# Moving the output clamp from GpSimd to the Vector engine, and staging each batch's U slice in a static GpSimd buffer

A Trainium2 kernel in raw Bass, reviewed for correctness before it was run.

## The reference

~~~python
import numpy as np
import jax
import jax.numpy as jnp
def _softmax(x, axis=-1):
    return jax.nn.softmax(x, axis=axis)
def _gelu(x):
    return jax.nn.gelu(x, approximate=True)
def _silu(x):
    return jax.nn.silu(x)
def _sigmoid(x):
    return jax.nn.sigmoid(x)
def _layernorm(x, axis=-1, eps=1e-05):
    m = jnp.mean(x, axis=axis, keepdims=True)
    v = jnp.var(x, axis=axis, keepdims=True)
    return (x - m) / jnp.sqrt(v + eps)
def _scatter_add(tgt, idx, src, axis=0):
    return tgt.at[idx].add(src)
def _segment_sum(src, seg, n):
    return jax.ops.segment_sum(src, seg, n)
kernel_name = 'mk_cond_resid_d2_seqx_r2_2ab1ba'
def setup_inputs(seed: int=0):
    np.random.seed(seed)
    _w = jnp.asarray
    def _rec_inputs():
        import jax
        import jax.numpy as jnp
        _rk = jax.random.key(seed)
        x = -0.000125 + 0.9999 * jax.random.normal(jax.random.fold_in(_rk, 1), (16, 512, 512), jnp.float32)
        _lenS = 512 - jax.random.randint(jax.random.fold_in(_rk, 7), (16,), 0, max(1, 512 // 4) + 1, jnp.int32)
        _lenS2 = 512 - jax.random.randint(jax.random.fold_in(_rk, 8), (16,), 0, max(1, 512 // 4) + 1, jnp.int32)
        cond_512 = 0.00782532 + 1.00527 * jax.random.normal(jax.random.fold_in(_rk, 11), (16, 256), jnp.float32)
        return (x, cond_512)
    x, cond_512 = _rec_inputs()
    def _L0_cond_setup():
        import jax, jax.numpy as jnp
        import numpy as np
        IN_DIM = 512
        OUT_DIM = 512
        MU_DIM = 256
        K = 30
        key = jax.random.key(seed)
        k1, k2, k3, k4, k5 = jax.random.split(key, 5)
        B, S = (16, 1024)
        x = jax.random.normal(k1, (B, S, IN_DIM), dtype=jnp.float32)
        mu = jax.random.normal(k2, (B, MU_DIM), dtype=jnp.float32)
        W_dec = jax.random.normal(k3, (MU_DIM, (IN_DIM + 1) * K), dtype=jnp.float32) / np.sqrt(MU_DIM)
        b_dec = jax.random.normal(k4, ((IN_DIM + 1) * K,), dtype=jnp.float32) * 0.01
        V = jax.random.normal(k5, (K, OUT_DIM), dtype=jnp.float32) / np.sqrt(K)
        return {'x': x, 'mu': mu, 'W_dec': W_dec, 'b_dec': b_dec, 'V': V}
    _L0_cond_all = _L0_cond_setup()
    _L0_cond_in = {k: v for k, v in _L0_cond_all.items() if k in ('W_dec', 'b_dec', 'V')}
    del _L0_cond_all
    def _L1_cond_setup():
        import jax, jax.numpy as jnp
        import numpy as np
        W_DIM = 256
        CLAMP = 256.0
        key = jax.random.key(seed)
        ks = jax.random.split(key, 6)
        B, L, C = (8, 4096, 512)
        return {'x': jax.random.normal(ks[0], (B, L, C), dtype=jnp.float32), 'w': jax.random.normal(ks[1], (B, W_DIM), dtype=jnp.float32), 'weight': jax.random.normal(ks[2], (C, C), dtype=jnp.float32), 'bias': jax.random.normal(ks[3], (C,), dtype=jnp.float32), 'affine_w': jax.random.normal(ks[4], (C, W_DIM), dtype=jnp.float32), 'affine_b': jnp.ones((C,), dtype=jnp.float32)}
    _L1_cond_all = _L1_cond_setup()
    _L1_cond_in = {k: v for k, v in _L1_cond_all.items() if k in ('weight', 'bias', 'affine_w', 'affine_b')}
    del _L1_cond_all
    return {'x': x, 'cond_512': cond_512, 'L0_cond_W_dec': _L0_cond_in['W_dec'], 'L0_cond_b_dec': _L0_cond_in['b_dec'], 'L0_cond_V': _L0_cond_in['V'], 'L1_cond_weight': _L1_cond_in['weight'], 'L1_cond_bias': _L1_cond_in['bias'], 'L1_cond_affine_w': _L1_cond_in['affine_w'], 'L1_cond_affine_b': _L1_cond_in['affine_b']}
def reference(x, cond_512, L0_cond_W_dec, L0_cond_b_dec, L0_cond_V, L1_cond_weight, L1_cond_bias, L1_cond_affine_w, L1_cond_affine_b):
    import jax
    import jax.numpy as jnp
    def _L0_cond_ref(x, mu, W_dec, b_dec, V):
        import jax, jax.numpy as jnp
        import numpy as np
        IN_DIM = 512
        OUT_DIM = 512
        MU_DIM = 256
        K = 30
        B = mu.shape[0]
        U = (mu @ W_dec + b_dec).reshape(B, IN_DIM + 1, K)
        param = jnp.einsum('bik,kj->bij', U, V)
        weight = param[:, :-1, :]
        bias = param[:, -1, :]
        out = jnp.einsum('bsd,bde->bse', x, weight)
        out = out + bias[:, None, :]
        return out
    def _L1_cond_ref(x, w, weight, bias, affine_w, affine_b):
        import jax, jax.numpy as jnp
        import numpy as np
        W_DIM = 256
        CLAMP = 256.0
        B, L, C = x.shape
        gain = 1.0 / np.sqrt(W_DIM).astype(np.float32)
        styles = w @ (affine_w * gain).T + affine_b
        ws = weight[None, :, :] * styles[:, None, :]
        dcoefs = jax.lax.rsqrt(jnp.sum(ws * ws, axis=2) + 1e-08)
        xm = x * styles[:, None, :]
        y = jnp.einsum('blc,oc->blo', xm, weight)
        y = y * dcoefs[:, None, :]
        y = jnp.clip(y + bias, -CLAMP, CLAMP)
        return y
    x = x + _L0_cond_ref(x, cond_512, L0_cond_W_dec, L0_cond_b_dec, L0_cond_V)
    x = x + _L1_cond_ref(x, cond_512, L1_cond_weight, L1_cond_bias, L1_cond_affine_w, L1_cond_affine_b)
    return x
_drawn_inputs = setup_inputs
def setup_inputs(seed=0):
    import zlib
    import numpy as np
    out = dict(_drawn_inputs(seed))
    spreads = {'L1_cond_affine_b': (1.0, 0.2)}
    factors = {'L0_cond_b_dec': 5.667}
    for name, (base, spread) in spreads.items():
        noise = np.random.default_rng([zlib.crc32(name.encode()), seed]).standard_normal(out[name].shape)
        drawn = base * np.exp(spread * noise) if base else spread * noise
        out[name] = jnp.asarray(drawn.astype(out[name].dtype))
    for name, factor in factors.items():
        out[name] = (out[name] * factor).astype(out[name].dtype)
    return out
~~~

## The kernel before

This version passed the check below.

~~~python
from contextlib import ExitStack
import concourse.bass as bass
from concourse import mybir
fp32 = mybir.dt.float32
fp32r = mybir.dt.float32r
ALU = mybir.AluOpType
ACT = mybir.ActivationFunctionType
P = 128
def build(nc, x, cond, w_dec, b_dec, v_mat, weight, bias, affine_w, affine_b, out):
    B, S, C = x.shape
    MU = cond.shape[1]
    K = v_mat.shape[0]
    CT, TT, MT = C // P, S // P, MU // P
    GR = P // 4
    CLAMP = 256.0
    EPS = 1e-8
    GAIN = 1.0 / MU ** 0.5
    TILE_COLS = P * K
    NT = CT
    TB = 4
    LAG = 2
    ctx = ExitStack()
    with ctx:
        def sb(name, shape, dt=fp32):
            return ctx.enter_context(nc.sbuf_tensor(name, shape, dt))
        def pb(name, shape):
            return ctx.enter_context(nc.psum_tensor(name, shape, fp32))
        def sem(name):
            return ctx.enter_context(nc.semaphore(name))
        ident = sb("ident", [P, P])
        cond_rows = sb("cond_rows", [B, MU])
        vec_rows = sb("vec_rows", [2 * CT, P])
        cond_vec = sb("cond_vec", [P, MT * B + 2 * CT])
        cond_t = cond_vec[:, 0:MT * B].rearrange("p (m b) -> p m b", m=MT)
        affb_col = cond_vec[:, MT * B:MT * B + CT]
        bias_col = cond_vec[:, MT * B + CT:MT * B + 2 * CT]
        dec = [sb(f"dec{n}", [P, MT, TILE_COLS]) for n in range(2)]
        dec_last = sb("dec_last", [P, MT, K])
        dec_last4 = sb("dec_last4", [P, MT, 4, GR])
        bdec_col = sb("bdec_col", [P, CT, K])
        bdec_last = sb("bdec_last", [P, 1])
        u_all = sb("u_all", [P, B, CT, GR])
        u_stat = [sb(f"u_stat{n}", [P, CT, 4, GR], fp32r) for n in range(2)]
        v_raw = sb("v_raw", [P, C])
        v_stat = sb("v_stat", [P, C], fp32r)
        w_hi = sb("w_hi", [P, CT, C], fp32r)
        w_lo = sb("w_lo", [P, CT, C], fp32r)
        style_sq = sb("style_sq", [P, CT, B])
        var = sb("var", [P, CT, B])
        inv = sb("inv", [P, CT, B])
        newton = sb("newton", [P, CT, B])
        S0, D0, U0, TAB = 0, CT, 2 * CT, 2 * CT + 1
        tab_all = sb("tab_all", [P, B, TAB])
        tab = [sb(f"tab{n}", [P, TAB]) for n in range(2)]
        x_in = [sb(f"x_in{n}", [P, TT, C]) for n in range(2)]
        xt_hi = sb("xt_hi", [P, CT, S], fp32r)
        xt_lo = sb("xt_lo", [P, CT, S], fp32r)
        h_stack = sb("h_stack", [P, S], fp32r)
        xm_hi = [sb(f"xm_hi{n}", [P, CT, S], fp32r) for n in range(2)]
        xm_lo = [sb(f"xm_lo{n}", [P, CT, S], fp32r) for n in range(2)]
        x1 = [sb(f"x1_{n}", [P, CT, S]) for n in range(2)]
        res = [sb(f"res{n}", [P, S]) for n in range(TB)]
        out_sb = [sb(f"out_sb{n}", [P, TT, C]) for n in range(2)]
        weight_rows, w_sq = out_sb
        affine_rows = x1[0][:, :, 0:MU]
        affine_t = x1[1][:, 0:MT, :]
        xt_ps = pb("xt_ps", [P, CT, S])
        h_ps = pb("h_ps", [P, S])
        y_ps = [pb(f"y_ps{n}", [P, S]) for n in range(2)]
        o_ps = pb("o_ps", [P, TT, P])
        cond_loaded = sem("cond_loaded")
        affine_loaded = sem("affine_loaded")
        weight_loaded = sem("weight_loaded")
        vec_loaded = sem("vec_loaded")
        bdec_loaded = sem("bdec_loaded")
        last_loaded = sem("last_loaded")
        v_loaded = sem("v_loaded")
        dec_loaded = [sem(f"dec_loaded{n}") for n in range(CT)]
        x_loaded = [sem(f"x_loaded{n}") for n in range(2)]
        out_stored = [sem(f"out_stored{n}") for n in range(2)]
        zeroed = sem("zeroed")
        ident_ready = sem("ident_ready")
        last_ready = sem("last_ready")
        setup_pe = sem("setup_pe")
        setup_act = sem("setup_act")
        setup_dve = sem("setup_dve")
        u_made = sem("u_made")
        u_kept = sem("u_kept")
        stat_hi = sem("stat_hi")
        stat_ready = sem("stat_ready")
        xt_done = sem("xt_done")
        xt_hi_done = sem("xt_hi_done")
        xt_lo_done = sem("xt_lo_done")
        h_done = sem("h_done")
        h_hi_done = sem("h_hi_done")
        h_stacked = sem("h_stacked")
        x1_done = sem("x1_done")
        xm_hi_done = sem("xm_hi_done")
        xm_lo_done = sem("xm_lo_done")
        x1_copied = sem("x1_copied")
        y_done = sem("y_done")
        y_scaled = sem("y_scaled")
        clipped = sem("clipped")
        res_ready = sem("res_ready")
        o_done = sem("o_done")
        o_copied = sem("o_copied")
        block = ctx.enter_context(nc.Block())
        x_v = x.rearrange("b (t p) c -> b p t c", p=P)
        out_v = out.rearrange("b (t p) c -> b p t c", p=P)
        dec_v = w_dec.rearrange("(m p) n -> p m n", p=P)
        TURNS = (1, B // 2 - 1)
        def run_steps(eng, step):
            for half in range(2):
                step(0, half, seen=half)
            with eng.Fori(*TURNS) as turn:
                for half in range(2):
                    step(turn, half, seen=2)
            for half in range(2):
                step(B // 2 - 1, half, seen=2, last=half == 1)
        @block.sync
        def _(eng):
            def load_dec(t):
                eng.dma_start(dec[t % 2][:, :, :], dec_v[:, :, t * TILE_COLS:(t + 1) * TILE_COLS])\
                    .then_inc(dec_loaded[t], 16)
            eng.dma_start(cond_rows[:, :], cond).then_inc(cond_loaded, 16)
            load_dec(0)
            eng.dma_start(affine_rows[:, :, :], affine_w.rearrange("(t p) m -> p t m", p=P))\
                .then_inc(affine_loaded, 16)
            eng.dma_start(weight_rows[:, :, :], weight.rearrange("(t p) c -> p t c", p=P))\
                .then_inc(weight_loaded, 16)
            load_dec(1)
            eng.dma_start(x_in[0][:, :, :], x_v[0]).then_inc(x_loaded[0], 16)
            for t in range(2, CT):
                eng.wait_ge(u_made, t - 1)
                load_dec(t)
            eng.dma_start(x_in[1][:, :, :], x_v[1]).then_inc(x_loaded[1], 16)
            def step(turn, half, seen, last=False):
                b = 2 * turn + half
                if not (last or (isinstance(turn, int) and turn == B // 2 - 1)):
                    eng.wait_ge(xt_done, CT * (b + 1))
                    eng.dma_start(x_in[half][:, :, :], x_v[b + 2]).then_inc(x_loaded[half], 16)
                eng.wait_ge(o_copied, NT * (b + 1))
                eng.dma_start(out_v[b], out_sb[half][:, :, :]).then_inc(out_stored[half], 16)
            run_steps(eng, step)
            for half in range(2):
                eng.wait_ge(out_stored[half], 16 * (B // 2))
        @block.scalar
        def _(eng):
            eng.dma_start(vec_rows[0:CT, :], affine_b.rearrange("(t p) -> t p", p=P)).then_inc(vec_loaded, 16)
            eng.dma_start(vec_rows[CT:2 * CT, :], bias.rearrange("(t p) -> t p", p=P)).then_inc(vec_loaded, 16)
            eng.dma_start(dec_last[:, :, :], dec_v[:, :, C * K:(C + 1) * K]).then_inc(last_loaded, 16)
            eng.dma_start(bdec_col[:, :, :], b_dec[0:C * K].rearrange("(t p k) -> p t k", p=P, k=K))\
                .then_inc(bdec_loaded, 16)
            eng.wait_ge(zeroed, 2)
            for g in range(4):
                eng.dma_start(v_raw[g * GR:g * GR + K, :], v_mat).then_inc(v_loaded, 16)
            for g in range(3):
                eng.dma_start(bdec_last[g * GR:g * GR + K, :],
                              b_dec[C * K:(C + 1) * K].rearrange("(k a) -> k a", a=1)).then_inc(bdec_loaded, 16)
            eng.wait_ge(v_loaded, 16 * 4)
            eng.activation(v_stat[:, :], v_raw[:, :], ACT.Identity).then_inc(setup_act, 1)
            eng.wait_ge(setup_pe, 1)
            eng.activation(cond_vec[:, :], h_ps[:, 0:MT * B + 2 * CT], ACT.Identity)\
                .then_inc(setup_act, 1)
            for m in range(MT):
                eng.wait_ge(setup_pe, 2 + m)
                eng.activation(affine_t[:, m, :], y_ps[m][:, :], ACT.Identity).then_inc(setup_act, 1)
            for c in range(CT):
                eng.wait_ge(setup_pe, 4 + c)
                eng.activation(w_hi[:, c, :], xt_ps[:, c, :], ACT.Identity).then_inc(setup_act, 1)
            for c in range(CT):
                eng.wait_ge(setup_dve, 2 + c)
                eng.activation(w_sq[:, c, :], xt_ps[:, c, :], ACT.Square).then_inc(setup_act, 1)
            eng.wait_ge(setup_dve, 8)
            eng.activation(inv[:, :, :], var[:, :, :], ACT.Sqrt).then_inc(setup_act, 1)
            def split_xt(turn, half):
                b = 2 * turn + half
                for c in range(CT):
                    eng.wait_ge(xt_done, CT * b + c + 1)
                    eng.activation(xt_hi[:, c, :], xt_ps[:, c, :], ACT.Identity).then_inc(xt_hi_done, 1)
            def stack_h(turn, half, seen):
                b = 2 * turn + half
                eng.wait_ge(h_done, b + 1)
                eng.activation(h_stack[:, :], h_ps[:, :], ACT.Identity, bias=tab[half][:, U0:U0 + 1])\
                    .then_inc(h_hi_done, 1)
            def split_x1(turn, half):
                b = 2 * turn + half
                for c in range(CT):
                    eng.wait_ge(x1_done, CT * b + c + 1)
                    eng.activation(xm_hi[half][:, c, :], xt_ps[:, c, :], ACT.Identity,
                                   scale=tab[half][:, S0 + c:S0 + c + 1]).then_inc(xm_hi_done, 1)
            def copy_x1(turn, half, seen):
                b = 2 * turn + half
                eng.wait_ge(xm_lo_done, CT * (b + 1))
                if seen >= 2:
                    eng.wait_ge(res_ready, NT * (b - 1))
                eng.activation(x1[half][:, :, :], xt_ps[:, :, :], ACT.Identity).then_inc(x1_copied, 1)
            def scale_y(turn, half, j, seen):
                n = NT * (2 * turn + half) + j
                eng.wait_ge(y_done, n + 1)
                if seen >= 1:
                    eng.wait_ge(o_done, n - TB + 1)
                eng.activation(res[j][:, :], y_ps[j % 2][:, :], ACT.Identity,
                               bias=bias_col[:, j:j + 1], scale=tab[half][:, D0 + j:D0 + j + 1])\
                    .then_inc(y_scaled, 1)
            eng.wait_ge(stat_ready, 1)
            split_xt(0, 0)
            stack_h(0, 0, 0)
            split_x1(0, 0)
            copy_x1(0, 0, 0)
            def step(turn, half, seen, last=False):
                nxt = (turn + half, 1 - half)
                scale_y(turn, half, 0, seen)
                if not last:
                    split_xt(*nxt)
                scale_y(turn, half, 1, seen)
                if not last:
                    eng.wait_ge(stat_ready, 2 * nxt[0] + nxt[1] + 1)
                    stack_h(*nxt, seen)
                scale_y(turn, half, 2, seen)
                if not last:
                    split_x1(*nxt)
                scale_y(turn, half, 3, seen)
                if not last:
                    copy_x1(*nxt, seen=seen + 1)
            run_steps(eng, step)
        @block.vector
        def _(eng):
            eng.wait_ge(setup_act, 1)
            eng.tensor_tensor(v_stat[GR:2 * GR, :], v_raw[GR:2 * GR, :], v_stat[GR:2 * GR, :].bitcast(fp32),
                              ALU.subtract).then_inc(setup_dve, 1)
            for c in range(CT):
                eng.wait_ge(setup_act, 5 + c)
                eng.tensor_tensor(w_lo[:, c, :], xt_ps[:, c, :], w_hi[:, c, :].bitcast(fp32),
                                  ALU.subtract).then_inc(setup_dve, 1)
            eng.wait_ge(setup_act, 2)
            eng.wait_ge(setup_pe, 8)
            s_view = tab_all[:, :, S0:S0 + CT].rearrange("p b c -> p c b")
            eng.scalar_tensor_tensor(s_view, o_ps[:, 0, 0:CT * B].rearrange("p (c b) -> p c b", c=CT), GAIN,
                                     affb_col.unsqueeze(2).broadcast_to([P, CT, B]),
                                     ALU.mult, ALU.add).then_inc(setup_dve, 1)
            eng.wait_ge(setup_dve, 6)
            eng.tensor_tensor(style_sq[:, :, :], s_view, s_view, ALU.mult).then_inc(setup_dve, 1)
            eng.wait_ge(setup_pe, 9)
            eng.tensor_scalar(var[:, :, :], o_ps[:, 1, 0:CT * B].rearrange("p (c b) -> p c b", c=CT), EPS, None,
                              ALU.add).then_inc(setup_dve, 1)
            eng.wait_ge(setup_act, 13)
            eng.reciprocal(inv[:, :, :], inv[:, :, :]).then_inc(setup_dve, 1)
            eng.wait_ge(setup_dve, 9)
            eng.tensor_tensor(newton[:, :, :], inv[:, :, :], inv[:, :, :], ALU.mult).then_inc(setup_dve, 1)
            eng.wait_ge(setup_dve, 10)
            eng.tensor_tensor(newton[:, :, :], newton[:, :, :], var[:, :, :], ALU.mult).then_inc(setup_dve, 1)
            eng.wait_ge(setup_dve, 11)
            eng.tensor_scalar(newton[:, :, :], newton[:, :, :], -0.5, 1.5, ALU.mult, ALU.add)\
                .then_inc(setup_dve, 1)
            eng.wait_ge(setup_dve, 12)
            eng.tensor_tensor(tab_all[:, :, D0:D0 + CT].rearrange("p b c -> p c b"), inv[:, :, :],
                              newton[:, :, :], ALU.mult).then_inc(setup_dve, 1)
            eng.wait_ge(setup_pe, 10)
            eng.wait_ge(bdec_loaded, 16 * 4)
            eng.tensor_scalar(tab_all[:, :, U0:U0 + 1], h_ps[:, 0:B].unsqueeze(2), bdec_last[:, 0:1], None,
                              ALU.add).then_inc(setup_dve, 1)
            eng.wait_ge(zeroed, 3)
            for t in range(CT):
                eng.wait_ge(u_made, t + 1)
                eng.tensor_tensor(u_all[:, :, t, 0:K].rearrange("p b k -> p k b"),
                                  y_ps[t % 2][:, 0:K * B].rearrange("p (k b) -> p k b", k=K),
                                  bdec_col[:, t, :].unsqueeze(2).broadcast_to([P, K, B]),
                                  ALU.add).then_inc(u_kept, 1)
            def split_xt(turn, half):
                b = 2 * turn + half
                for c in range(CT):
                    eng.wait_ge(xt_hi_done, CT * b + c + 1)
                    eng.tensor_tensor(xt_lo[:, c, :], xt_ps[:, c, :], xt_hi[:, c, :].bitcast(fp32),
                                      ALU.subtract).then_inc(xt_lo_done, 1)
            def stack_h(turn, half):
                b = 2 * turn + half
                lo = slice(2 * GR, 3 * GR)
                eng.wait_ge(h_hi_done, b + 1)
                eng.scalar_tensor_tensor(h_stack[lo, :], h_ps[lo, :], tab[half][lo, U0:U0 + 1],
                                         h_stack[lo, :].bitcast(fp32), ALU.add, ALU.subtract)\
                    .then_inc(h_stacked, 1)
            def split_x1(turn, half):
                b = 2 * turn + half
                for c in range(CT):
                    eng.wait_ge(xm_hi_done, CT * b + c + 1)
                    eng.scalar_tensor_tensor(xm_lo[half][:, c, :], xt_ps[:, c, :], tab[half][:, S0 + c:S0 + c + 1],
                                             xm_hi[half][:, c, :].bitcast(fp32), ALU.mult, ALU.subtract)\
                        .then_inc(xm_lo_done, 1)
            def copy_out(turn, half, j, seen):
                b = 2 * turn + half
                if j == 0 and seen >= 2:
                    eng.wait_ge(out_stored[half], 16 * turn)
                eng.wait_ge(o_done, NT * b + j + 1)
                eng.tensor_copy(out_sb[half][:, :, j * P:(j + 1) * P], o_ps[:, :, :]).then_inc(o_copied, 1)
            split_xt(0, 0)
            stack_h(0, 0)
            split_x1(0, 0)
            def step(turn, half, seen, last=False):
                nxt, prev = (turn + half, 1 - half), (turn + half - 1, 1 - half)
                if not last:
                    split_xt(*nxt)
                if seen >= 1:
                    copy_out(*prev, 2, seen - 1)
                if not last:
                    stack_h(*nxt)
                if seen >= 1:
                    copy_out(*prev, 3, seen - 1)
                if not last:
                    split_x1(*nxt)
                copy_out(turn, half, 0, seen)
                copy_out(turn, half, 1, seen)
                if last:
                    copy_out(turn, half, 2, seen)
                    copy_out(turn, half, 3, seen)
            run_steps(eng, step)
        @block.gpsimd
        def _(eng):
            eng.memset(v_raw[:, :], 0.0).then_inc(zeroed, 1)
            eng.memset(bdec_last[:, :], 0.0).then_inc(zeroed, 1)
            eng.memset(ident[:, :], 0.0).then_inc(ident_ready, 1)
            eng.wait_ge(ident_ready, 1)
            eng.affine_select(out=ident[:, :], in_=ident[:, :], compare_op=ALU.not_equal, fill=1.0,
                              base=0, pattern=[[-1, P]], channel_multiplier=1).then_inc(ident_ready, 1)
            eng.memset(u_all[:, :, :, :], 0.0).then_inc(zeroed, 1)
            eng.memset(dec_last4[:, :, :, :], 0.0).then_inc(last_ready, 1)
            eng.wait_ge(last_ready, 1)
            eng.wait_ge(last_loaded, 16)
            eng.tensor_copy(dec_last4[:, :, 0:3, 0:K],
                            dec_last[:, :, :].unsqueeze(2).broadcast_to([P, MT, 3, K])).then_inc(last_ready, 1)
            def prepare(turn, half):
                b = 2 * turn + half
                u_b = u_all[:, b, :, :]
                eng.tensor_copy(u_stat[half][:, :, 0:3, :], u_b.unsqueeze(2).broadcast_to([P, CT, 3, GR]))\
                    .then_inc(stat_hi, 1)
                eng.tensor_copy(tab[half][:, :], tab_all[:, b, :])
                eng.wait_ge(stat_hi, b + 1)
                eng.tensor_tensor(u_stat[half][:, :, 3, :], u_b, u_stat[half][:, :, 0, :].bitcast(fp32),
                                  ALU.subtract).then_inc(stat_ready, 1)
            eng.wait_ge(u_kept, CT)
            eng.wait_ge(setup_dve, 14)
            prepare(0, 0)
            prepare(0, 1)
            def step(turn, half, seen, last=False):
                b = 2 * turn + half
                for j in range(NT):
                    n = NT * b + j
                    eng.wait_ge(y_scaled, n + 1)
                    eng.tensor_scalar(res[j][:, :], res[j][:, :], CLAMP, -CLAMP, ALU.min, ALU.max)\
                        .then_inc(clipped, 1)
                    if j == 0:
                        eng.wait_ge(x1_copied, b + 1)
                    eng.wait_ge(clipped, n + 1)
                    eng.tensor_tensor(res[j][:, :], res[j][:, :], x1[half][:, j, :], ALU.add)\
                        .then_inc(res_ready, 1)
                if not (isinstance(turn, int) and turn == B // 2 - 1):
                    prepare(turn + 1, half)
            run_steps(eng, step)
        @block.tensor
        def _(eng):
            eng.wait_ge(ident_ready, 2)
            eng.wait_ge(cond_loaded, 16)
            for m in range(MT):
                eng.transpose(h_ps[:, m * B:(m + 1) * B], cond_rows[:, m * P:(m + 1) * P], ident[0:B, 0:B])
            eng.wait_ge(vec_loaded, 32)
            eng.transpose(h_ps[:, MT * B:MT * B + 2 * CT], vec_rows[:, :], ident[0:2 * CT, 0:2 * CT])\
                .then_inc(setup_pe, 1)
            eng.wait_ge(affine_loaded, 16)
            for m in range(MT):
                for c in range(CT):
                    last = eng.transpose(y_ps[m][:, c * P:(c + 1) * P], affine_rows[:, c, m * P:(m + 1) * P],
                                         ident[:, :])
                last.then_inc(setup_pe, 1)
            eng.wait_ge(weight_loaded, 16)
            for c in range(CT):
                for o in range(CT):
                    last = eng.transpose(xt_ps[:, c, o * P:(o + 1) * P], weight_rows[:, o, c * P:(c + 1) * P],
                                         ident[:, :])
                last.then_inc(setup_pe, 1)
            eng.wait_ge(setup_act, 4)
            for c in range(CT):
                for m in range(MT):
                    last = eng.matmul(o_ps[:, 0, c * B:(c + 1) * B], affine_t[:, m, c * P:(c + 1) * P],
                                      cond_t[:, m, :], start=m == 0, stop=m == MT - 1)
            last.then_inc(setup_pe, 1)
            eng.wait_ge(setup_act, 12)
            eng.wait_ge(setup_dve, 7)
            for o in range(CT):
                for c in range(CT):
                    last = eng.matmul(o_ps[:, 1, o * B:(o + 1) * B], w_sq[:, c, o * P:(o + 1) * P],
                                      style_sq[:, c, :], start=c == 0, stop=c == CT - 1)
            last.then_inc(setup_pe, 1)
            eng.wait_ge(last_ready, 2)
            for m in range(MT):
                last = eng.matmul(h_ps[:, 0:B], dec_last4[:, m, :, :].rearrange("p g k -> p (g k)"),
                                  cond_t[:, m, :], start=m == 0, stop=m == MT - 1)
            last.then_inc(setup_pe, 1)
            for t in range(CT):
                eng.wait_ge(dec_loaded[t], 16)
                if t >= 2:
                    eng.wait_ge(u_kept, t - 1)
                for k in range(K):
                    for m in range(MT):
                        last = eng.matmul(y_ps[t % 2][:, k * B:(k + 1) * B],
                                          dec[t % 2][:, m, k:k + (P - 1) * K + 1:K], cond_t[:, m, :],
                                          start=m == 0, stop=m == MT - 1)
                last.then_inc(u_made, 1)
            def transpose_x(turn, half, first=False):
                b = 2 * turn + half
                eng.wait_ge(x_loaded[half], 16 * (turn + 1))
                if not first:
                    eng.wait_ge(x1_copied, b)
                for c in range(CT):
                    for t in range(TT):
                        last = eng.matmul(xt_ps[:, c, t * P:(t + 1) * P], x_in[half][:, t, c * P:(c + 1) * P],
                                          ident[:, :], is_transpose=True, start=t == 0, stop=False,
                                          skip_group_check=True)
                    last.then_inc(xt_done, 1)
            def product_h(turn, half):
                b = 2 * turn + half
                eng.wait_ge(stat_ready, b + 1)
                for c in range(CT):
                    u_c = u_stat[half][:, c, :, :].rearrange("p g k -> p (g k)")
                    for part, x_part, parted in ((0, xt_hi, xt_hi_done), (1, xt_lo, xt_lo_done)):
                        eng.wait_ge(parted, CT * b + c + 1)
                        last = eng.matmul(h_ps[:, :], u_c, x_part[:, c, :], start=c == 0 and part == 0,
                                          stop=c == CT - 1 and part == 1)
                last.then_inc(h_done, 1)
            def add_rank(turn, half):
                b = 2 * turn + half
                eng.wait_ge(h_stacked, b + 1)
                for c in range(CT):
                    eng.matmul(xt_ps[:, c, :], v_stat[:, c * P:(c + 1) * P], h_stack[:, :], start=False,
                               stop=True, skip_group_check=True).then_inc(x1_done, 1)
            def main_tile(turn, half, j, seen):
                b = 2 * turn + half
                n = NT * b + j
                if seen >= 1 or j >= 2:
                    eng.wait_ge(y_scaled, n - 1)
                cols = slice(j * P, (j + 1) * P)
                for c in range(CT):
                    if j == 0:
                        eng.wait_ge(xm_lo_done, CT * b + c + 1)
                    eng.matmul(y_ps[j % 2][:, :], w_hi[:, c, cols], xm_hi[half][:, c, :], start=c == 0, stop=False)
                    eng.matmul(y_ps[j % 2][:, :], w_hi[:, c, cols], xm_lo[half][:, c, :], start=False, stop=False)
                    last = eng.matmul(y_ps[j % 2][:, :], w_lo[:, c, cols], xm_hi[half][:, c, :], start=False,
                                      stop=c == CT - 1)
                last.then_inc(y_done, 1)
            def transpose_out(turn, half, j, seen):
                n = NT * (2 * turn + half) + j
                eng.wait_ge(res_ready, n + 1)
                if seen >= 1 or j >= 1:
                    eng.wait_ge(o_copied, n)
                for t in range(TT):
                    last = eng.transpose(o_ps[:, t, :], res[j][:, t * P:(t + 1) * P], ident[:, :])
                last.then_inc(o_done, 1)
            transpose_x(0, 0, first=True)
            product_h(0, 0)
            add_rank(0, 0)
            def step(turn, half, seen, last=False):
                nxt, prev = (turn + half, 1 - half), (turn + half - 1, 1 - half)
                main_tile(turn, half, 0, seen)
                if not last:
                    transpose_x(*nxt)
                if seen >= 1:
                    transpose_out(*prev, NT - 2, seen)
                main_tile(turn, half, 1, seen)
                if not last:
                    product_h(*nxt)
                if seen >= 1:
                    transpose_out(*prev, NT - 1, seen)
                main_tile(turn, half, 2, seen)
                if not last:
                    add_rank(*nxt)
                transpose_out(turn, half, 0, seen)
                main_tile(turn, half, 3, seen)
                transpose_out(turn, half, 1, seen)
                if last:
                    transpose_out(turn, half, 2, seen)
                    transpose_out(turn, half, 3, seen)
            run_steps(eng, step)
_INS = ["x", "cond_512", "L0_cond_W_dec", "L0_cond_b_dec", "L0_cond_V", "L1_cond_weight", "L1_cond_bias",
        "L1_cond_affine_w", "L1_cond_affine_b"]
def kernel(**inputs):
    import numpy as _np
    import concourse.bacc as _bacc
    from concourse import mybir as _mybir
    from concourse.bass_utils import run_bass_kernel_spmd as _run
    nc = _bacc.Bacc("TRN2", target_bir_lowering=False, num_devices=1)
    arrays, args = {}, []
    for name in _INS:
        a = _np.ascontiguousarray(inputs[name])
        arrays[f"in_{name}_dram"] = a
        args.append(nc.dram_tensor(f"in_{name}_dram", a.shape, _mybir.dt.from_np(a.dtype), kind="ExternalInput").ap())
    shape = tuple(inputs["x"].shape)
    args.append(nc.dram_tensor("out_0_dram", shape, _mybir.dt.float32, kind="ExternalOutput").ap())
    build(nc, *args)
    r = _run(nc, [arrays], core_ids=[0])
    return r.results[0]["out_0_dram"]
~~~

## The change

The change takes work off GpSimd in the steady loop. The clamp of each result tile now runs on the Vector engine, in the gaps between its split and copy-out work, so GpSimd only adds the residual and prepares the next batch. `prepare` copies the batch's slice of `u_all` into a fixed buffer `u_b`, so the subtraction that forms the low part works on static addresses. One semaphore, `u_fetched`, counts the two copies that the subtraction depends on.

~~~diff
--- before.py
+++ after.py
@@ -39,8 +39,9 @@
         dec_last4 = sb("dec_last4", [P, MT, 4, GR])
         bdec_col = sb("bdec_col", [P, CT, K])
         bdec_last = sb("bdec_last", [P, 1])
         u_all = sb("u_all", [P, B, CT, GR])
+        u_b = sb("u_b", [P, CT, GR])
         u_stat = [sb(f"u_stat{n}", [P, CT, 4, GR], fp32r) for n in range(2)]
         v_raw = sb("v_raw", [P, C])
         v_stat = sb("v_stat", [P, C], fp32r)
         w_hi = sb("w_hi", [P, CT, C], fp32r)
@@ -85,9 +86,9 @@
         setup_act = sem("setup_act")
         setup_dve = sem("setup_dve")
         u_made = sem("u_made")
         u_kept = sem("u_kept")
-        stat_hi = sem("stat_hi")
+        u_fetched = sem("u_fetched")
         stat_ready = sem("stat_ready")
         xt_done = sem("xt_done")
         xt_hi_done = sem("xt_hi_done")
         xt_lo_done = sem("xt_lo_done")
@@ -292,8 +293,12 @@
                 if j == 0 and seen >= 2:
                     eng.wait_ge(out_stored[half], 16 * turn)
                 eng.wait_ge(o_done, NT * b + j + 1)
                 eng.tensor_copy(out_sb[half][:, :, j * P:(j + 1) * P], o_ps[:, :, :]).then_inc(o_copied, 1)
+            def clip(turn, half, j):
+                eng.wait_ge(y_scaled, NT * (2 * turn + half) + j + 1)
+                eng.tensor_scalar(res[j][:, :], res[j][:, :], CLAMP, -CLAMP, ALU.min, ALU.max)\
+                    .then_inc(clipped, 1)
             split_xt(0, 0)
             stack_h(0, 0)
             split_x1(0, 0)
             def step(turn, half, seen, last=False):
@@ -301,15 +306,19 @@
                 if not last:
                     split_xt(*nxt)
                 if seen >= 1:
                     copy_out(*prev, 2, seen - 1)
+                clip(turn, half, 0)
                 if not last:
                     stack_h(*nxt)
                 if seen >= 1:
                     copy_out(*prev, 3, seen - 1)
+                clip(turn, half, 1)
                 if not last:
                     split_x1(*nxt)
                 copy_out(turn, half, 0, seen)
+                clip(turn, half, 2)
+                clip(turn, half, 3)
                 copy_out(turn, half, 1, seen)
                 if last:
                     copy_out(turn, half, 2, seen)
                     copy_out(turn, half, 3, seen)
@@ -329,14 +338,14 @@
             eng.tensor_copy(dec_last4[:, :, 0:3, 0:K],
                             dec_last[:, :, :].unsqueeze(2).broadcast_to([P, MT, 3, K])).then_inc(last_ready, 1)
             def prepare(turn, half):
                 b = 2 * turn + half
-                u_b = u_all[:, b, :, :]
-                eng.tensor_copy(u_stat[half][:, :, 0:3, :], u_b.unsqueeze(2).broadcast_to([P, CT, 3, GR]))\
-                    .then_inc(stat_hi, 1)
                 eng.tensor_copy(tab[half][:, :], tab_all[:, b, :])
-                eng.wait_ge(stat_hi, b + 1)
-                eng.tensor_tensor(u_stat[half][:, :, 3, :], u_b, u_stat[half][:, :, 0, :].bitcast(fp32),
+                eng.tensor_copy(u_b[:, :, :], u_all[:, b, :, :]).then_inc(u_fetched, 1)
+                eng.tensor_copy(u_stat[half][:, :, 0:3, :],
+                                u_all[:, b, :, :].unsqueeze(2).broadcast_to([P, CT, 3, GR])).then_inc(u_fetched, 1)
+                eng.wait_ge(u_fetched, 2 * (b + 1))
+                eng.tensor_tensor(u_stat[half][:, :, 3, :], u_b[:, :, :], u_stat[half][:, :, 0, :].bitcast(fp32),
                                   ALU.subtract).then_inc(stat_ready, 1)
             eng.wait_ge(u_kept, CT)
             eng.wait_ge(setup_dve, 14)
             prepare(0, 0)
@@ -344,11 +353,8 @@
             def step(turn, half, seen, last=False):
                 b = 2 * turn + half
                 for j in range(NT):
                     n = NT * b + j
-                    eng.wait_ge(y_scaled, n + 1)
-                    eng.tensor_scalar(res[j][:, :], res[j][:, :], CLAMP, -CLAMP, ALU.min, ALU.max)\
-                        .then_inc(clipped, 1)
                     if j == 0:
                         eng.wait_ge(x1_copied, b + 1)
                     eng.wait_ge(clipped, n + 1)
                     eng.tensor_tensor(res[j][:, :], res[j][:, :], x1[half][:, j, :], ALU.add)\
~~~

## The check

The check is the build for the chip, then a run in the instruction-level simulator with its race detector on. The run must end, and the outputs must be finite and agree with the reference within bounds. The ways it can end:

A. it passes
B. a data race: two accesses to the same memory (SBUF, PSUM or DRAM) that nothing orders, a PSUM bank conflict among them
C. a semaphore race: a wait that different increments can meet, or an increment or clear that is not ordered with a wait and can change what the wait sees
D. deadlock or hang: instructions wait on each other for ever, whether the build finds the cycle, the simulator stops, or the run times out
E. NaN or inf turns up in an output or on the way
F. wrong values: finite, but they differ from the reference by more than the check allows
G. a read of memory that was never written or still holds another tile's data, or an access out of bounds
H. the build refuses the kernel: no space, an operand or instruction that the hardware rules do not allow, or a check of the builder such as low-precision accumulation
I. the chip stops the program with an error

## The review, before the run

**Reuse of `u_b` (least trusted).** There is one `u_b` for both halves, and GpSimd both writes and reads it.
- Within one `prepare`, the two copies each increment `u_fetched`, and `eng.wait_ge(u_fetched, 2 * (b + 1))` stands before the subtract. The counts are 2, 4, … 32 for b = 0…15, all from one engine, so both copies have finished.
- Across calls, the next copy into `u_b` must follow the previous subtract's read. In the loop this holds through semaphores. `prepare(b+2)` follows `clipped` 4b+4, which follows ACT's `scale_y(b,3)`. ACT reached that only after waiting for `stat_ready` b+2, the increment of `prepare(b+1)`'s subtract.
- Only `prepare(0, 0)` and `prepare(0, 1)` run back to back. There the overwrite follows the read by program order alone, with the `tab` copy between. This is write-after-read on an in-order queue, with the same partitions on the same Q7 core, and a core finishes its share of one instruction before starting the next (the Trainium skill, GPSIMD Engine Reference). It is safe unless the detector demands a semaphore for same-engine write-after-read. The old kernel has no clear example to settle that.

**`res[j]`.** ACT writes it and increments `y_scaled`. Vector clamps in place after `y_scaled` n+1 and increments `clipped`. GpSimd adds after `clipped` n+1, PE reads after `res_ready`, and ACT rewrites after `o_done` n-3. Every handover has a wait.

**The `y_scaled` wait removed from GpSimd.** It also protected `tab[half]` from being overwritten while ACT still read it. `clipped` 4b+4 comes from a Vector instruction that waited for `y_scaled` 4b+4, so the order survives. Vector's own reads of `tab[half]` precede `x1_copied` b+1, through `xm_lo_done`.

**`tab` copy without an increment.** It still precedes the `stat_ready` increment on the same engine, as in the version that passed.

**`u_stat[half]`.** PE's `product_h(b)` precedes `main_tile(b,2)` and hence `clipped` 4b+3, well before `prepare(b+2)`.

**Deadlock, step b on Vector.**
- clip 0 needs `scale_y(b,0)`, hence `main_tile(b,0)`; neither needs later Vector work.
- `stack_h(b+1)` needs `product_h(b+1)`, hence `stat_ready` b+2. `prepare(b+1)` follows GpSimd's adds of b-1, whose four clips ended in Vector step b-1.
- `copy_out(b-1,3)` needs the transpose after `product_h`, and `clip(b-1,3)`, already done.
- clip 1 needs `main_tile(b,1)`, ahead of `product_h` on PE.
- `copy_out(b,0)` needs add 0, hence clip 0 and `x1_copied` b+1, both earlier.
- clip 3 needs `main_tile(b,3)`, which PE reaches after `transpose_out(b,0)`. That does not depend on clip 2 or 3.
- `copy_out(b,1)` needs clip 1 and `copy_out(b,0)`.

The first step has no previous copies. The last step drops the next-batch work and appends copies 2 and 3, after all four clips. No cycle appears.

**Semaphore counts.** `clipped` rises four times per batch, to 64, with GpSimd waits 4b+j+1. `u_fetched` rises twice per batch. Each has one incrementing engine and is never cleared.

**Space.** `u_b` adds 4·32·4 = 512 bytes per partition. The SBUF total is about 208,900 bytes before padding, against about 208 KiB usable (the Trainium skill, SBUF — State Buffer). PSUM is unchanged: 4+1+2+1 = 8 banks.

**PSUM.** The clips touch SBUF only, and the semaphores between ACT, Vector and PE on `xt_ps`, `h_ps` and `o_ps` are unchanged.

**Operands and numerics.** The clamp is a single-source fp32 `tensor_scalar` in place over 128 partitions. `u_b` is fp32 with the shape [128, 4, 32] of its source, fully written before it is read. The low part is still exact U minus rounded U, and the clamp still precedes the residual add, so values are unchanged.

Chances: A 0.79, B 0.12, C 0.02, D 0.03, E 0.005, F 0.015, G 0.005, H 0.01, I 0.005.

Forecast: A.

## The result

The version failed with a data race.

~~~text
RaceCondition: Single-core race (core 0)
WRITE(u_b) without proper synchronization with prior op READ(u_b) which is Pool instruction #16, but this WRITE is only synchronized with Pool instructions through #15.
Prior Instruction I-759 :  PL TensorTensor wait:S[u_fetched]>=2 out=[dt.float32r@u_stat0_set+96:[[512, 128], [128, 4], [1, 32]]] in=[dt.float32@u_b_set:[[128, 128], [1, 128]], dt.float32@u_stat0_set:[[512, 128], [128, 4], [1, 32]]] op=AluOpType.subtract  update:S[stat_ready]++1
Current Instruction I-761 :  PL TensorCopy out=[dt.float32@u_b_set:[[128, 128], [1, 128]]] in=[dt.float32@u_all_set+128:[[2048, 128], [1, 128]]]  update:S[u_fetched]++1
~~~

## The repair

A later version passed the same check. Against the failing version:

~~~diff
--- before.py
+++ after.py
@@ -40,7 +40,7 @@
         bdec_col = sb("bdec_col", [P, CT, K])
         bdec_last = sb("bdec_last", [P, 1])
         u_all = sb("u_all", [P, B, CT, GR])
-        u_b = sb("u_b", [P, CT, GR])
+        u_b = [sb(f"u_b{n}", [P, CT, GR]) for n in range(2)]
         u_stat = [sb(f"u_stat{n}", [P, CT, 4, GR], fp32r) for n in range(2)]
         v_raw = sb("v_raw", [P, C])
         v_stat = sb("v_stat", [P, C], fp32r)
@@ -340,11 +340,11 @@
             def prepare(turn, half):
                 b = 2 * turn + half
                 eng.tensor_copy(tab[half][:, :], tab_all[:, b, :])
-                eng.tensor_copy(u_b[:, :, :], u_all[:, b, :, :]).then_inc(u_fetched, 1)
+                eng.tensor_copy(u_b[half][:, :, :], u_all[:, b, :, :]).then_inc(u_fetched, 1)
                 eng.tensor_copy(u_stat[half][:, :, 0:3, :],
                                 u_all[:, b, :, :].unsqueeze(2).broadcast_to([P, CT, 3, GR])).then_inc(u_fetched, 1)
                 eng.wait_ge(u_fetched, 2 * (b + 1))
-                eng.tensor_tensor(u_stat[half][:, :, 3, :], u_b[:, :, :], u_stat[half][:, :, 0, :].bitcast(fp32),
+                eng.tensor_tensor(u_stat[half][:, :, 3, :], u_b[half][:, :, :], u_stat[half][:, :, 0, :].bitcast(fp32),
                                   ALU.subtract).then_inc(stat_ready, 1)
             eng.wait_ge(u_kept, CT)
             eng.wait_ge(setup_dve, 14)
~~~

## Which parts matter

Each of these was run through the same check:

- only the part of the repair at lines 343 to 343 (from `eng.tensor_copy(u_b[:, :, :], u_all[:, b, :, :]).then_inc(u_fetched, 1`) of the failing version: was refused by the build ("IndexError: too many indices for AP: access pattern is 2-dimensional, but 3 were indexed /   line 503, in kernel: build(nc, *args) /   line 326, in build: @block.gpsimd")
- only the part of the repair at lines 347 to 347 (from `eng.tensor_tensor(u_stat[half][:, :, 3, :], u_b[:, :, :], u_stat[half]`) of the failing version: was refused by the build ("IndexError: too many indices for AP: access pattern is 2-dimensional, but 3 were indexed /   line 503, in kernel: build(nc, *args) /   line 326, in build: @block.gpsimd")
- the repair without its part at lines 43 to 43 (from `u_b = sb("u_b", [P, CT, GR])`) of the failing version: was refused by the build ("IndexError: too many indices for AP: access pattern is 2-dimensional, but 3 were indexed /   line 503, in kernel: build(nc, *args) /   line 326, in build: @block.gpsimd")

## Why

**The fault.** There is one `u_b`, and two consecutive GpSimd calls use it: `prepare(0, 0)` and `prepare(0, 1)`, with no wait between the first call's last read and the second call's write.

Each call issues four instructions:
1. a copy into `tab[half]`, with no increment
2. a copy into `u_b`, which increments `u_fetched`
3. a copy into `u_stat[half]`, which increments `u_fetched`
4. after `eng.wait_ge(u_fetched, 2 * (b + 1))`, the subtract, which reads `u_b` and increments `stat_ready`

**Matching the message.** I-759 is the subtract of b = 0. It waits for `S[u_fetched]>=2`, which is 2 · (0 + 1), and it writes `u_stat0`. I-761 is the `u_b` copy of b = 1. Its source is `u_all_set+128`, and one batch of `u_all` is CT · GR = 4 · 32 = 128 elements. The instruction between them is the copy into `tab[1]`.

The last wait GpSimd passed before I-761 is the subtract's own. It proves that both copies of b = 0 are complete, and it proves nothing about the subtract. This fits the wording: the prior read is "Pool instruction #16", and the write is "only synchronized with Pool instructions through #15". The subtract's only signal is `stat_ready`, and nothing waits on that before I-761. Program order on one engine did not count as synchronization for the detector.

**Why only this pair is exposed.** By the code, later reuses are ordered. `prepare` for batch b+2 follows GpSimd's wait for `clipped` 4b+4. Before the last two scalings of batch b, ACT waits for `stat_ready` b+2, the subtract of batch b+1. The order then runs through `y_scaled` and `clipped` back to GpSimd. The failing version stopped at the first pair, so its later trips were not run.

**The repair.** Line 43 makes two buffers, and lines 343 and 347 select `u_b[half]` for the write and the read. `prepare(0, 1)` now writes a different buffer from the one `prepare(0, 0)` reads, so the conflicting pair is gone. Each half's next write comes in the loop, behind the chain above. This is a cure, because it removes the overlap.

The partial runs do not separate the three lines. Each was refused with the same `IndexError`, since indexing a single tensor with `[half]` leaves too few dimensions. They show that lines 343 and 347 need line 43. Line 43 alone was not run.

Everything else the change did is unrelated. The clip on Vector, the removed `y_scaled` wait, the unsignalled `tab` copy and the `u_fetched` counts all stand in the version that passed.

A smaller repair would keep one buffer and put `eng.wait_ge(stat_ready, 1)` between the two opening calls. It was not run.

## On a chip

Probably only the checker objects. The Trainium skill, GPSIMD Engine Reference, says a Q7 core starts its next instruction when it has finished its share of the current one, and here the read and the overwrite cover the same partitions and so the same core. That is an inference: the stale-data hazard measured there is a read across cores, and no chip run of this write-after-read is shown.

## The review in hindsight

The review named the cause but chose another letter. It put `u_b` first as least trusted and said that between `prepare(0, 0)` and `prepare(0, 1)` "the overwrite follows the read by program order alone". It also argued rightly that the loop's later reuses are ordered through `stat_ready`, `y_scaled` and `clipped`.

The step that went wrong is "It is safe unless the detector demands a semaphore for same-engine write-after-read." That argues from how a Q7 core behaves, while the check includes a race detector that follows waits. The condition was left open and then counted in favour of a pass, with 0.12 on a data race.

The code gave a hint. On GpSimd and Vector the earlier kernel puts waits between dependent accesses of one engine: `eng.wait_ge(ident_ready, 1)`, `eng.wait_ge(last_ready, 1)` and the `setup_dve` chain on `newton` all separate instructions of one engine. The review was right that the old kernel has no clear example, since none of these is a pure write-after-read. Still, `u_b` was the only tensor written in `prepare` without a copy per half, and its last reader signalled a semaphore that GpSimd never waits on.

## What to carry to other kernels

When a view is replaced by a staging buffer, look for the last read of the buffer and then for a wait that covers that read before the next write, even when both are on one engine. A wait gives no cover to instructions issued after those whose increments it counts, so the instruction that performs the wait is not itself covered. Check opening calls that run back to back apart from the loop, since semaphores that order the steady state may not yet stand between them. A buffer per half removes the conflict between neighbouring batches, but the next reuse of each half must still be shown to be ordered.
